# A change to a kernel

A Trainium2 kernel in raw Bass. Each change is traced through the code before it is run; then its result is given, and at the end why.

## The inputs

The reference program's inputs, by name, type and shape:

~~~text
x: float32 [4, 512, 256]
ctx_768: float32 [4, 64, 192]
L0_xattn_Wq: float32 [256, 256]
L0_xattn_bq: float32 [256]
L0_xattn_Wk: float32 [192, 256]
L0_xattn_bk: float32 [256]
L0_xattn_Wv: float32 [192, 256]
L0_xattn_bv: float32 [256]
L0_xattn_Wo: float32 [256, 256]
L0_xattn_bo: float32 [256]
L0_xattn_ln_g: float32 [256]
L0_xattn_ln_b: float32 [256]
L0_xattn_W1: float32 [256, 1024]
L0_xattn_b1: float32 [1024]
L0_xattn_W2: float32 [1024, 256]
L0_xattn_b2: float32 [256]
L1_xattn_Wq1: float32 [256, 1024]
L1_xattn_Wk1: float32 [256, 1024]
L1_xattn_Wv1: float32 [256, 1024]
L1_xattn_Wo1: float32 [1024, 256]
L1_xattn_bo1: float32 [256]
L1_xattn_Wq2: float32 [256, 1024]
L1_xattn_Wk2: float32 [192, 1024]
L1_xattn_Wv2: float32 [192, 1024]
L1_xattn_Wo2: float32 [1024, 256]
L1_xattn_bo2: float32 [256]
L1_xattn_Wp: float32 [256, 2048]
L1_xattn_bp: float32 [2048]
L1_xattn_Wf: float32 [1024, 256]
L1_xattn_bf: float32 [256]
L1_xattn_g1: float32 [256]
L1_xattn_b1: float32 [256]
L1_xattn_g2: float32 [256]
L1_xattn_b2: float32 [256]
L1_xattn_g3: float32 [256]
L1_xattn_b3: float32 [256]
L2_xattn_pre_w1: float32 [192, 256]
L2_xattn_pre_w2: float32 [256, 256]
L2_xattn_norm_w: float32 [4, 256]
L2_xattn_in_proj_w: float32 [4, 1024, 256]
L2_xattn_conv_w: float32 [4, 512, 4]
L2_xattn_conv_b: float32 [4, 512]
L2_xattn_x_proj_w: float32 [4, 48, 512]
L2_xattn_dt_proj_w: float32 [4, 512, 16]
L2_xattn_dt_proj_b: float32 [4, 512]
L2_xattn_A_log: float32 [4, 512, 16]
L2_xattn_D_param: float32 [4, 512]
L2_xattn_out_proj_w: float32 [4, 256, 512]
L2_xattn_final_norm_w: float32 [256]
L3_xattn_ln1_g: float32 [256]
L3_xattn_ln1_b: float32 [256]
L3_xattn_ln2_g: float32 [256]
L3_xattn_ln2_b: float32 [256]
L3_xattn_ln3_g: float32 [256]
L3_xattn_ln3_b: float32 [256]
L3_xattn_sa_wq: float32 [256, 256]
L3_xattn_sa_bq: float32 [256]
L3_xattn_sa_wk: float32 [256, 256]
L3_xattn_sa_bk: float32 [256]
L3_xattn_sa_wv: float32 [256, 256]
L3_xattn_sa_bv: float32 [256]
L3_xattn_sa_wo: float32 [256, 256]
L3_xattn_sa_bo: float32 [256]
L3_xattn_ca_wq: float32 [256, 256]
L3_xattn_ca_bq: float32 [256]
L3_xattn_ca_wk: float32 [256, 192]
L3_xattn_ca_bk: float32 [256]
L3_xattn_ca_wv: float32 [256, 192]
L3_xattn_ca_bv: float32 [256]
L3_xattn_ca_wo: float32 [256, 256]
L3_xattn_ca_bo: float32 [256]
L3_xattn_mlp_w1: float32 [1024, 256]
L3_xattn_mlp_b1: float32 [1024]
L3_xattn_mlp_w2: float32 [256, 1024]
L3_xattn_mlp_b2: float32 [256]
~~~

## The kernel

This version passes the check below. Parts that the changes do not touch are left out, as marked.

~~~python
import numpy as np
from contextlib import ExitStack
import concourse.bass as bass
from concourse import mybir
F32 = mybir.dt.float32
ALU = mybir.AluOpType
ACT = mybir.ActivationFunctionType
AX = mybir.AxisListType
P = 128
B = 4
T = 512
D = 256
# ... lines 13 to 20 left out
L = 4
DI = 512
NE = DI // P
DS = 16
DR = 16
S2 = KEYS + T
NX = DR + 2 * DS
BANK = 512
CHUNKS = [(0, 256), (256, 512), (768, 512), (1280, 512), (1792, 512)]
NI = len(CHUNKS)
ITEMS = L * NI
# ... lines 32 to 42 left out
    at, out = 0, {}
# ... lines 44 to 60 left out
V2, V2N = columns(("norm", 2), ("cw", NE * 4), ("cb", NE), ("dtb", NE), ("D", NE), ("A", NE * DS))
# ... lines 62 to 67 left out
def width(g):
    return CHUNKS[g % NI][1]
# ... lines 70 to 73 left out
def border(g):
    s, w = CHUNKS[g % NI]
    return next((b * S2 - s for b in range(1, B) if s < b * S2 < s + w), None)
# ... lines 77 to 81 left out
def written(g, e):
    return 16 * sum(len(pieces(i)) * (NE if i < g else e + 1) for i in range(g + 1))
def gathered(g, e):
    return 16 * sum(4 * len(pieces(i)) * sum(1 for f in range(NE) if f % 2 == e % 2 and (i < g or f <= e))
                    for i in range(g + 1))
def tiles_d(g):
    return list(range(width(g) // P // 2))
def tiles_p(g):
    return list(range(width(g) // P // 2, width(g) // P))
class Steps:
    def __init__(self, sem, known):
        self.sem, self.known, self.n, self.names = sem, known, 0, {}
    def step(self, name=None):
        self.n += 1
        if name is not None:
            assert name not in self.names, name
            self.names[name] = self.n
        return 1
    def at(self, name):
        return self.known.get(name, 1)
class Program:
    def __init__(self, sems, known):
        self.pe, self.act, self.dve, self.pool = (
            Steps(s, known.get(n, {})) for s, n in zip(sems, ("pe", "act", "dve", "pool")))
        self.where = {}
        self.known_where = known.get("where", {})
    def bank_of(self, job):
        return self.known_where.get(job, 0)
    def result(self):
        return {"pe": self.pe.names, "act": self.act.names, "dve": self.dve.names,
                "pool": self.pool.names, "where": self.where}
class Ring:
    def __init__(self, prog, view, slots):
        self.prog, self.view, self.slots, self.i, self.last = prog, view, slots, 0, [None] * len(slots)
    def take(self, job, steps, emptied):
        k = self.i % len(self.slots)
        self.i += 1
# ... lines 119 to 124 stand in the diff
        self.pairs, self.ends, self.closing = [], {}, {}
        for k, (heads, half, g, _) in enumerate(blocks):
            for i in range(0, len(heads), 2):
                for qt in (2 * half, 2 * half + 1):
                    self.pairs.append((k, i, qt))
            self.ends[len(self.pairs) - 1] = k
            self.closing[g] = k
        self.n = len(self.pairs)
    def unit(self, u):
        k, i, qt = self.pairs[u // 2]
        return self.blocks[k][0][i + u % 2], qt
    def block_of(self, u):
        return self.pairs[u // 2][0]
    def units_of(self, k):
        return [u for u in range(2 * self.n) if self.block_of(u) == k]
    def by_act(self, u):
        return bool(self.act_every) and u % self.act_every == self.act_every - 1
    def flipped(self, ptr, u):
        k, i, qt = self.pairs[u // 2]
        return ptr[k % 2][:, i + u % 2, :, (qt % 2) * P:(qt % 2 + 1) * P]
def build(nc, known, x_in, ctx_in, cst_in, w0_in, w1a_in, w1b_in, v0_in, w2_in, v2_in, w3_in, v3_in, out):
    found = {}
    stack = ExitStack()
    with stack:
        sem = lambda name: stack.enter_context(nc.semaphore(name))
        pe_done, act_done, dve_done, pool_done = (sem(n) for n in ("pe_done", "act_done", "dve_done", "pool_done"))
        engine_sems = (pe_done, act_done, dve_done, pool_done)
        const_loaded, w0_loaded, w1a_loaded, w1b_loaded, w3_loaded = (
            sem(n) for n in ("const_loaded", "w0_loaded", "w1a_loaded", "w1b_loaded", "w3_loaded"))
        x_loaded, x_stored, layer_loaded = sem("x_loaded"), sem("x_stored"), sem("layer_loaded")
        per_block = (*engine_sems, x_loaded, x_stored, layer_loaded)
# ... lines 156 to 160 left out
        def bank(i):
# ... lines 162 to 168 left out
        class Dense:
            def __init__(self, name, sb, heads):
                self.name = name
                self.count_anew()
                norm = sb("norm", [P, 2 * ND, T])
                self.dx = norm[:, 0:ND, :]
                self.sq = norm[:, ND:2 * ND, :]
                self.rs = sb("rs", [P, T])
                self.eps = sb("eps", [P, 1])
                self.ln = sb("ln", [P, ND, T])
                self.pr = sb("pr", [P, 6, T])
                self.ptr = tuple(t[:, :, :].rearrange("p a t -> p (a t)")[:, 0:heads * NT * 2 * P]
                                 .rearrange("p (h k t) -> p h k t", h=heads, k=NT)
                                 for t in (sb("ptr", [P, 2 * heads, T]),
                                           norm if heads == 2 else sb("ptr1", [P, 2 * heads, T])))
                self.mx = sb("mx", [P, 4, H // 2])
                self.sm = sb("sm", [P, 4, H // 2])
                self.ri = sb("ri", [P, 4, H // 2])
                self.nm, self.smh, self.rih = self.mx[:, 0, :], self.sm[:, 0, :], self.ri[:, 0, :]
            def count_anew(self):
                self.prog = prog = Program(engine_sems, known.get(self.name, {}))
                self.lin = Ring(prog, bank, [0, 1])
                self.scr = Ring(prog, bank, [2, 3, 4, 5])
                self.trn = Ring(prog, bank, [6, 7])
                return prog
            def pe_linear(self, pe, name, w, x, nk, tiles, of, width=T):
                p = self.prog
                for j in tiles:
                    b, emptied = self.lin.take(f"{name} {j}", of, f"{name} {j} out")
                    if emptied:
                        pe.wait_ge(*emptied)
                    for k in range(nk):
                        mm = nc.tensor.matmul(b[:, 0:width], w[:, k, j * P:(j + 1) * P], x[:, k, 0:width],
                                              start=k == 0, stop=k == nk - 1)
                    mm.then_inc(pe_done, p.pe.step(f"{name} {j}"))
            def full(self, job):
                return bank(self.prog.bank_of(job))
            def pe_norm(self, pe, name, x, ready, rms=False):
                p = self.prog
                if not rms:
                    pe.wait_ge(*ready)
                    b, emptied = self.lin.take(f"{name} mean", p.dve, f"{name} centred {ND - 1}")
# ... lines 211 to 215 left out
                b, emptied = self.lin.take(f"{name} var", p.act, f"{name} log")
# ... lines 217 to 222 left out
            def act_norm(self, act, name, src=None):
                p = self.prog
# ... lines 225 to 236 left out
            def dve_norm(self, dve, name, x, g, b):
                p = self.prog
# ... lines 239 to 252 left out
            def dve_residual(self, dve, name, x, bias):
                p = self.prog
# ... lines 255 to 259 left out
            def pe_mlp(self, pe, name, ready, w1, w2, hid):
                p = self.prog
# ... lines 262 to 265 left out
            def act_mlp(self, act, name, b1, hid):
                p = self.prog
# ... lines 268 to 273 left out
            def pe_cross(self, pe, name, q, kbd, vbd, wide_heads):
                p = self.prog
                units = self.cross_units()
                def scores(u):
                    qt, g = units[u]
                    b, emptied = self.scr.take(f"{name} s {u}", p.dve, f"{name} shifted {u}")
# ... lines 280 to 288 left out
                def flip(u):
                    b, emptied = self.trn.take(f"{name} t {u}", p.act, f"{name} flipped {u}")
# ... lines 291 to 303 left out
                if wide_heads:
                    for f in range(8):
                        b, emptied = self.lin.take(f"{name} o {f}", p.dve, f"{name} o {f} out")
# ... lines 307 to 310 left out
                else:
                    for g in range(2):
                        b, emptied = self.lin.take(f"{name} o {g}", p.dve, f"{name} o {g} out")
# ... lines 314 to 319 left out
            def dve_cross(self, dve, name):
                p = self.prog
# ... lines 322 to 348 left out
            def act_cross(self, act, name):
                p = self.prog
# ... lines 351 to 363 left out
            def pool_cross(self, pool, name):
                p = self.prog
# ... lines 366 to 370 left out
            def pe_self(self, pe, name, q, k_of, v_of, plan):
                p = self.prog
                banks = {}
                def scores(i):
                    found = [self.scr.take(f"{name} s {u}", p.act, f"{name} exp {u}") for u in (2 * i, 2 * i + 1)]
# ... lines 376 to 383 left out
                def flip(u):
                    of = p.act if plan.by_act(u) else p.dve
                    b, emptied = self.trn.take(f"{name} t {u}", of, f"{name} flipped {u}")
# ... lines 387 to 393 left out
                def weigh(k):
                    heads, half, g, opens = plan.blocks[k]
                    if opens:
                        banks[g], emptied = self.lin.take(f"{name} o {g}", p.dve, f"{name} o {g} out")
# ... lines 398 to 403 left out
                    for kt in range(NT):
                        for n, h in enumerate(heads):
                            values, rows, first, last = v_of(h, kt)
                            mm = nc.tensor.matmul(banks[g][rows, half * 2 * P:(half + 1) * 2 * P], values,
# ... lines 408 to 417 left out
            def dve_self(self, dve, name, plan, dst, bias=None):
                p = self.prog
# ... lines 420 to 444 left out
                for i in range(plan.n + 5):
# ... lines 446 to 458 left out
                    k = plan.ends.get(i - 4)
                    if k in plan.closing.values():
                        output(plan.blocks[k][2])
            def act_self(self, act, name, plan):
                p = self.prog
# ... lines 464 to 484 left out
            def pool_self(self, pool, name, plan):
                p = self.prog
# ... lines 487 to 491 left out
        with ExitStack() as mem:
            def sb(name, shape):
                return mem.enter_context(nc.sbuf_tensor(f"a_{name}", shape, F32))
# ... lines 495 to 533 left out
            for b in range(B):
                pr = st.count_anew()
                with nc.Block() as block:
# ... lines 537 to 547 left out
                    def _(pe):
# ... lines 549 to 551 left out
                        bk, emptied = st.lin.take("pre1", pr.act, "pre1 out")
# ... lines 553 to 560 left out
                        bk, emptied = st.lin.take("k0", pr.act, "k0 out")
# ... lines 562 to 569 left out
                        bk, emptied = st.lin.take("v0", pr.dve, "v0 out")
# ... lines 571 to 578 left out
                        bk, emptied = st.lin.take("pre2", pr.act, "pre2 out")
# ... lines 580 to 594 left out
                        st.pe_norm(pe, "n1", x, (dve_done, pr.dve.at("x0 sum")))
# ... lines 596 to 600 left out
                        for t in range(NT):
                            for c in range(2):
                                bk, emptied = st.lin.take(f"v1 {t} {c}", pr.dve, f"v1 {t} {c} out")
# ... lines 604 to 621 left out
                        bk, emptied = st.lin.take("k2", pr.act, "k2 out")
# ... lines 623 to 632 left out
                        for c in range(2):
                            bk, emptied = st.lin.take(f"v2 {c}", pr.dve, f"v2 {c} out")
# ... lines 635 to 703 left out
                    def _(dve):
# ... lines 705 to 736 left out
                        pr.dve.names["x0 sum"] = pr.dve.n
# ... lines 738 to 780 left out
        with ExitStack() as mem:
            def sb(name, shape):
                return mem.enter_context(nc.sbuf_tensor(f"m_{name}", shape, F32))
            b_written, b_loaded_0, b_loaded_1, wb_loaded = (
                sem(n) for n in ("b_written", "b_loaded_0", "b_loaded_1", "wb_loaded"))
            b_loaded = (b_loaded_0, b_loaded_1)
            rows = nc.dram_tensor("b_rows", (2, DS, BANK), F32, kind="Internal").ap()
            wa, wb = sb("wa", [P, W2A]), sb("wb", [P, W2N - W2A])
            va, am = sb("va", [P, 2, V2N]), sb("am", [P, 2, NE * DS])
            line = nc.dram_tensor("x_line", (NE, P, B * (CTX3 + S2)), F32, kind="Internal").ap()
            x_written, x_gathered_0, x_gathered_1, taps_loaded = (
                sem(n) for n in ("x_written", "x_gathered_0", "x_gathered_1", "taps_loaded"))
            x_gathered = (x_gathered_0, x_gathered_1)
            dcw = sb("dcw", [P, NE, 4, 32])
            cwt, cwr = sb("cwt", [P, 4, 4 * NE]), sb("cwr", [P, NE, 4])
            stack4 = sb("stack4", [P, 32])
            none = sb("none", [P, NE * B * CTX3])
            h = sb("h", [P, ND, B * S2])
            xc = sb("xc", [P, NE, BANK])
            xr = sb("xr", [P, 2, 4, BANK])
            xi = sb("xi", [P, 2, NE, BANK])
            zs = sb("zs", [P, 2, NE, BANK])
            dt = sb("dt", [P, 2, NE, BANK])
            us = sb("u", [P, 2, NE, BANK])
            bc = sb("bc", [P, 2, NT, NX])
            sq = sb("sq", [P, ND, BANK])
            xd = sb("xd", [NX, BANK])
            xn = sb("xn", [P, ND, BANK])
            bb = sb("bb", [P, 2, 4, BANK])
            db = sb("db", [P, 4, BANK])
            hh = sb("hh", [P, 2, NE, BANK])
            kept = sb("kept", [P, DS, NE])
            yt, yp = sb("yt", [P, 2, 2, DI]), sb("yp", [P, 2, DI])
            ys = sb("ys", [P, 2, DI])
            yg = sb("yg", [P, NE, BANK])
            eps2 = sb("eps", [P, 1])
            half_bias = sb("half_bias", [P, NE])
            DECAY, SUMS, TURN_D, TURN_P, SIDES = (0, 1, 2), (3, 4), 5, 6, (7,)
# ... lines 819 to 836 stand in the diff
                return next((i for i in range(g - 1, -1, -1) if k < len(tiles_p(i))), None)
            def neighbours(g):
                return (g - 1 if g else None), (g + 1 if g + 1 < ITEMS else None)
            with nc.Block() as block:
                @block.gpsimd
                def _(pool):
                    nc.gpsimd.memset(eps2[:, :], EPS).then_inc(pool_done, 1)
                    nc.gpsimd.memset(none[:, :], 0.0).then_inc(pool_done, 1)
                    nc.gpsimd.tensor_tensor(stack4[:, :], ident[:, 0:32], ident[:, 32:64], ALU.add).then_inc(pool_done, 1)
                    for k in (2, 3):
                        pool.wait_ge(pool_done, k + 1)
                        nc.gpsimd.tensor_tensor(stack4[:, :], stack4[:, :], ident[:, 32 * k:32 * k + 32], ALU.add)\
                            .then_inc(pool_done, 1)
                    pool.wait_ge(pool_done, 5)
                @block.sync
                def _(sp):
                    sp.wait_ge(pool_done, 2)
                    for e in range(NE):
                        sp.dma_start(line[e].rearrange("p (b s) -> p b s", b=B)[:, :, 0:CTX3],
                                     none[:, e * B * CTX3:(e + 1) * B * CTX3].rearrange("p (b s) -> p b s", b=B))\
                            .then_inc(x_stored, 16)
                    sp.wait_ge(x_stored, 16 * NE)
            end_of_block()
            with nc.Block() as block:
                @block.sync
                def _(sp):
                    def weights(layer):
                        sp.dma_start(wa[:, :], w2_in[layer][:, 0:W2A]).then_inc(layer_loaded, 16)
                        sp.dma_start(va[:, layer % 2, :], v2_in[layer]).then_inc(layer_loaded, 16)
                        if layer:
                            sp.wait_ge(dve_done, pr.dve.at(f"sorted {layer - 1}"))
# ... lines 868 to 884 left out
                    def chunk(g, c):
# ... lines 886 to 889 left out
                        w = width(g)
# ... lines 891 to 899 left out
                    def state_rows(g):
                        sp.wait_ge(act_done, pr.act.at(f"{g} xd"))
                        sp.dma_start(rows[g % 2][:, 0:width(g)], xd[DR:DR + DS, 0:width(g)]).then_inc(b_written, 16)
# ... lines 903 to 908 left out
                    for g in range(ITEMS):
                        layer, more = layer_of(g), g + 1 < ITEMS
# ... lines 911 to 928 left out
                    for i in range(B):
                        sp.wait_ge(dve_done, pr.dve.at(f"{ITEMS - NI + i + 1} h 1"))
# ... lines 931 to 936 left out
                    for s in b_loaded:
                        sp.wait_ge(s, 16 * 2 * ITEMS)
                @block.tensor
                def _(pe):
                    def product(job, of, emptied, pairs, first, end, w, m=P):
                        if first == 0:
                            _, freed = sides.take(job, of, emptied)
                            if freed:
                                pe.wait_ge(*freed)
                        n = len(pairs)
                        for k in range(first, end):
                            lhs, rhs = pairs[k]
                            mm = nc.tensor.matmul(full(job)[0:m, 0:w], lhs, rhs, start=k == 0, stop=k == n - 1)
                        if end == n:
                            mm.then_inc(pe_done, pr.pe.step(job))
                    def in_proj(g, j):
                        w = width(g)
# ... lines 954 to 959 left out
                    def conv(g, e):
                        w = width(g)
                        b, freed = sides.take(f"{g} conv {e}", pr.dve, f"{g} xi {e}")
                        if freed:
                            pe.wait_ge(*freed)
# ... lines 965 to 971 left out
                    def x_proj(g, first):
                        w = width(g)
# ... lines 974 to 978 left out
                    def dt_proj(g, e):
                        w = width(g)
# ... lines 981 to 984 left out
                    def turn_rows(g):
                        s, freed = sides.take(f"{g} bc", pr.dve, f"{g} bc out")
                        if freed:
                            pe.wait_ge(*freed)
                        for t in range(width(g) // P):
# ... lines 990 to 992 left out
                    def y_back(g, e):
                        s, freed = sides.take(f"{g} yf {e}", pr.dve, f"{g} yd {e}")
                        if freed:
                            pe.wait_ge(*freed)
                        if e == 0:
                            pe.wait_ge(dve_done, pr.dve.at(f"{g} y {LAST} {tiles_d(g)[-1]}"))
                            pe.wait_ge(act_done, pr.act.at(f"{g} sum {len(tiles_p(g)) - 1} out"))
# ... lines 1000 to 1004 left out
                    def out_proj(g, j, first):
                        w = width(g)
# ... lines 1007 to 1012 left out
                    def side(q, post, pre):
                        if pre is not None:
                            if q == VAR:
                                pe.wait_ge(act_done, pr.act.at(f"{pre} squares"))
                                product(f"{pre} var", pr.dve, f"{pre} xn",
                                        [(mean_w, sq[:, j, 0:width(pre)]) for j in range(ND)], 0, ND, width(pre))
                            for j in range(NE):
                                if q == IN[j]:
                                    in_proj(pre, j)
                                if q == Z[j]:
                                    in_proj(pre, NE + j)
                                if q == CONV[j]:
                                    conv(pre, j)
                                if q == DTP + 2 * j:
                                    dt_proj(pre, j)
                            if q in (XD, XD + 1):
                                x_proj(pre, 2 * (q - XD))
                            if q == BCT:
                                turn_rows(pre)
                        if post is not None:
                            for e in range(NE):
                                if q == YF[e]:
                                    y_back(post, e)
                            for j in range(ND):
                                for half in range(2):
                                    if q == OUT[j] + half:
                                        out_proj(post, j, 2 * half)
                    def turn(g, n, t):
                        if t in tiles_d(g):
                            s, freed = turn_d.take(f"{g} ht {n} {t}", pr.dve, f"{g} y {n} {t}")
                        else:
                            s, freed = turn_p.take(f"{g} ht {n} {t}", pr.act, f"{g} ys {n} {t}")
                        if t == 0:
                            pe.wait_ge(dve_done, pr.dve.at(f"{g} scan {n} {NE - 1}"))
                        if freed:
                            pe.wait_ge(*freed)
                        for e in range(NE):
                            mm = nc.tensor.transpose(s[:, e * P:(e + 1) * P], hh[:, n % 2, e, t * P:(t + 1) * P], ident)
# ... lines 1051 to 1056 stand in the diff
                            .then_inc(pe_done, pr.pe.step(f"{g} sum {n} {k}"))
                    def outputs(g, n, e):
                        d, p = tiles_d(g), tiles_p(g)
                        if e == 0:
                            turn(g, n, d[0])
                            turn(g, n, p[0])
                        if e == 2 and len(d) > 1:
                            turn(g, n, p[1])
                            turn(g, n, d[1])
# ... lines 1066 to 1076 stand in the diff
                                add(*earlier, 1)
                            side(NE * n + e, *neighbours(g))
                        before, earlier = (g, n), before
                    for e in range(NE):
                        outputs(*before, e)
# ... lines 1082 to 1087 stand in the diff
                def _(act):
                    def decay(u):
                        g, n, e = units[u]
                        w = width(g)
                        if n == 0:
                            if e == 0:
                                act.wait_ge(act_done, pr.act.at(f"{g} dt"))
                            if border(g) is not None:
                                act.wait_ge(pool_done, pr.pool.at(f"{g} cut"))
                            if g % NI == 0 and e == 0:
                                act.wait_ge(pool_done, pr.pool.at(f"rates {layer_of(g)}"))
                        if u >= len(DECAY):
                            i, m, f = units[u - len(DECAY)]
                            act.wait_ge(dve_done, pr.dve.at(f"{i} scan {m} {f}"))
                        nc.scalar.activation(bank(DECAY[u % len(DECAY)])[:, 0:w], dt[:, g % 2, e, 0:w], ACT.Exp,
                                             scale=am[:, layer_of(g) % 2, e * DS + n:e * DS + n + 1])\
                            .then_inc(act_done, pr.act.step(f"{g} da {n} {e}"))
                    def scaled(g, n, k):
                        t = tiles_p(g)[k]
                        if n:
                            act.wait_ge(pe_done, pr.pe.at(f"{g} sum {n - 1} {k}"))
                        elif before_in_bank(g, k) is not None:
                            act.wait_ge(pe_done, pr.pe.at(f"{before_in_bank(g, k)} sum {LAST} {k}"))
                        act.wait_ge(pe_done, pr.pe.at(f"{g} ht {n} {t}"))
                        nc.scalar.activation(ys[:, k, :], bank(TURN_P), ACT.Identity,
                                             scale=bc[:, g % 2, t, DR + DS + n:DR + DS + n + 1], bias=0.0)\
                            .then_inc(act_done, pr.act.step(f"{g} ys {n} {t}"))
                    def keep(g, n):
                        if last_of(g):
                            return
                        act.wait_ge(dve_done, pr.dve.at(f"{g} scan {n} {NE - 1}"))
                        nc.scalar.activation(kept[:, n, :].unsqueeze(2), hh[:, n % 2, :, width(g) - 1:width(g)], ACT.Copy)\
                            .then_inc(act_done, pr.act.step(f"{g} keep {n}"))
                    def side(q, post, pre):
                        if post is not None:
                            for k in range(len(tiles_p(post))):
                                if q == 4 + 2 * k:
                                    act.wait_ge(pe_done, pr.pe.at(f"{post} sum {LAST} {k}"))
                                    if post:
                                        act.wait_ge(pe_done, pr.pe.at(f"{post - 1} yf {NE - 1}"))
                                    nc.scalar.activation(yp[:, k, :], bank(SUMS[k]), ACT.Copy)\
                                        .then_inc(act_done, pr.act.step(f"{post} sum {k} out"))
                        if pre is not None:
                            prepare(q, pre, width(pre))
                    def prepare(q, g, w):
# ... lines 1133 to 1149 left out
                        for j in range(NE):
                            if q == IN[j] + 1:
# ... lines 1152 to 1165 left out
                                    .then_inc(act_done, pr.act.step(f"{g} conv {j} out"))
                                act.wait_ge(act_done, pr.act.n)
                                nc.scalar.activation(s, xi[:, g % 2, j, 0:w], ACT.Tanh)\
                                    .then_inc(act_done, pr.act.step(f"{g} tanh {j}"))
                            if q == DTP + 2 * j + 1:
                                act.wait_ge(pe_done, pr.pe.at(f"{g} dt {j}"))
                                if j == 0 and g >= 2:
                                    act.wait_ge(pool_done, pr.pool.at(f"{g - 2} u {NE - 1}"))
                                nc.scalar.activation(dt[:, g % 2, j, 0:w], full(f"{g} dt {j}")[:, 0:w], ACT.Identity,
                                                     bias=vec2(g, "dtb", j))\
                                    .then_inc(act_done, pr.act.step(f"{g} dt {j} in"))
                            if q == Z[j] + 1:
                                if j == 0 and g >= 2:
                                    act.wait_ge(pool_done, pr.pool.at(f"{g - 2} yg {NE - 1}"))
                                act.wait_ge(pe_done, pr.pe.at(f"{g} in {NE + j}"))
                                nc.scalar.activation(zs[:, g % 2, j, 0:w], full(f"{g} in {NE + j}")[:, 0:w], ACT.Tanh, scale=0.5)\
                                    .then_inc(act_done, pr.act.step(f"{g} in {NE + j} out"))
                        if q == SOFT:
                            act.wait_ge(act_done, pr.act.at(f"{g} dt {NE - 1} in"))
                            nc.scalar.activation(dt[:, g % 2, :, 0:w], dt[:, g % 2, :, 0:w], ACT.Softplus)\
                                .then_inc(act_done, pr.act.step(f"{g} dt"))
                        if q == XD + 2:
                            act.wait_ge(pe_done, pr.pe.at(f"{g} xd"))
                            if g:
                                act.wait_ge(pe_done, pr.pe.at(f"{g - 1} bc"))
                                act.wait_ge(b_written, 16 * g)
                            nc.scalar.activation(xd[:, 0:w], full(f"{g} xd")[0:NX, 0:w], ACT.Copy)\
                                .then_inc(act_done, pr.act.step(f"{g} xd"))
                        if q == 20 and g % NI == 0:
                            act.wait_ge(layer_loaded, 32 * (layer_of(g) + 1))
                            nc.scalar.activation(am[:, layer_of(g) % 2, :],
# ... lines 1197 to 1203 stand in the diff
                    before = None
                    for g, n in steps:
                        for e in range(NE):
                            u = NE * (DS * g + n) + e + 2
                            if u < len(units):
                                decay(u)
                            if before and e == 1:
                                scaled(*before, 0)
                            if before and e == 2:
                                keep(*before)
                            if before and e == 3 and len(tiles_p(before[0])) > 1:
                                scaled(*before, 1)
                            side(NE * n + e, *neighbours(g))
                        before = (g, n)
                    for k in range(len(tiles_p(before[0]))):
                        scaled(*before, k)
                    for q in range(NE * DS):
                        side(q, ITEMS - 1, None)
                @block.vector
                def _(dve):
                    def side(q, post, pre):
                        if post is not None:
                            w, at = width(post), start_of(post)
                            for e in range(NE):
                                if q == YF[e] + 1:
                                    s = full(f"{post} yf {e}")[:, 0:w]
                                    if (e, post > 0) == (0, True):
                                        dve.wait_ge(pe_done, pr.pe.at(f"{post - 1} out 1"))
                                    dve.wait_ge(pe_done, pr.pe.at(f"{post} yf {e}"))
                                    nc.vector.scalar_tensor_tensor(yg[:, e, 0:w], xi[:, post % 2, e, 0:w],
                                                                   vec2(post, "D", e), s, ALU.mult, ALU.add)\
                                        .then_inc(dve_done, pr.dve.step(f"{post} yd {e}"))
                            for j in range(ND):
                                if q == OUT[j] + 2:
# ... lines 1238 to 1240 left out
                        if pre is not None:
                            prepare(q, pre, width(pre))
                    def prepare(q, g, w):
# ... lines 1244 to 1263 left out
                        for e in range(NE):
# ... lines 1265 to 1269 left out
                            if q == Z[e] + 2:
# ... lines 1271 to 1274 left out
                        if q == BCT + 1:
                            n = w // P
                            dve.wait_ge(pe_done, pr.pe.at(f"{g} bc"))
                            nc.vector.tensor_copy(bc[:, g % 2, 0:n, :],
                                                  full(f"{g} bc")[:, 0:n * NX].rearrange("p (i c) -> p i c", i=n))\
                                .then_inc(dve_done, pr.dve.step(f"{g} bc out"))
                    def scan(g, n, e):
                        w, u = width(g), NE * (DS * g + n) + e
                        dve.wait_ge(act_done, pr.act.at(f"{g} da {n} {e}"))
                        dve.wait_ge(pool_done, pr.pool.at(f"{g} db {n} {e}"))
                        if e == 0:
                            if DS * g + n >= 2:
                                i, m = divmod(DS * g + n - 2, DS)
                                dve.wait_ge(pe_done, pr.pe.at(last_turn(i, m)))
                                if not last_of(i):
                                    dve.wait_ge(act_done, pr.act.at(f"{i} keep {m}"))
                            if g % NI:
                                dve.wait_ge(act_done, pr.act.at(f"{g - 1} keep {n}"))
                        nc.vector.tensor_tensor_scan(hh[:, n % 2, e, 0:w], bank(DECAY[u % len(DECAY)])[:, 0:w],
                                                     db[:, u % 4, 0:w], kept[:, n, e:e + 1] if g % NI else 0.0,
                                                     ALU.mult, ALU.add)\
                            .then_inc(dve_done, pr.dve.step(f"{g} scan {n} {e}"))
                    def add(g, n, t):
                        y, c = yt[:, g % 2, t, :], bc[:, g % 2, t, DR + DS + n:DR + DS + n + 1]
                        dve.wait_ge(pe_done, pr.pe.at(f"{g} ht {n} {t}"))
                        if n == 0:
                            nc.vector.tensor_scalar(y, bank(TURN_D), c, None, ALU.mult)\
                                .then_inc(dve_done, pr.dve.step(f"{g} y {n} {t}"))
                        else:
                            dve.wait_ge(dve_done, pr.dve.at(f"{g} y {n - 1} {t}"))
                            nc.vector.scalar_tensor_tensor(y, bank(TURN_D), c, y, ALU.mult, ALU.add)\
                                .then_inc(dve_done, pr.dve.step(f"{g} y {n} {t}"))
# ... lines 1307 to 1313 stand in the diff
                        for e in range(NE):
                            scan(g, n, e)
                            if before:
                                adds(*before, e)
                            side(NE * n + e, *neighbours(g))
                        before = (g, n)
                    for e in range(NE):
                        adds(*before, e)
                    for q in range(NE * DS):
                        side(q, ITEMS - 1, None)
                @block.gpsimd
                def _(pool):
                    def state_input(u):
                        g, n, e = units[u]
                        w, at = width(g), 4 * g + n // 4
                        if e == 0 and n % 4 == 0:
                            pool.wait_ge(b_loaded[at % 2], 16 * (at // 2 + 1))
                        if n == 0:
                            pool.wait_ge(pool_done, pr.pool.at(f"{g} u {e}"))
                        if u >= 4:
                            i, m, f = units[u - 4]
                            pool.wait_ge(dve_done, pr.dve.at(f"{i} scan {m} {f}"))
                        nc.gpsimd.tensor_tensor(db[:, u % 4, 0:w], us[:, g % 2, e, 0:w], bb[:, at % 2, n % 4, 0:w],
                                                ALU.mult).then_inc(pool_done, pr.pool.step(f"{g} db {n} {e}"))
                    def rates(layer):
                        pool.wait_ge(act_done, pr.act.at(f"rates {layer}"))
                        nc.gpsimd.tensor_scalar(am[:, layer % 2, :], am[:, layer % 2, :], -1.0, -SLOWEST,
                                                ALU.mult, ALU.min).then_inc(pool_done, pr.pool.step(f"rates {layer}"))
                    def taps(g):
                        layer = layer_of(g)
                        pool.wait_ge(dve_done, pr.dve.at(f"sorted {layer}"))
# ... lines 1345 to 1350 left out
                        for e in range(NE):
                            for j in range(4):
                                nc.gpsimd.tensor_scalar(dcw[:, e, j, :], stack4[:, :], cwr[:, e, j:j + 1], 1.0,
                                                        ALU.mult, ALU.mult)\
                                    .then_inc(pool_done, pr.pool.step(f"taps {layer}" if (e, j) == (NE - 1, 3) else None))
                    def side(q, post, pre):
                        if post is not None:
                            w = width(post)
                            for e in range(NE):
                                if q == YF[e] + 2:
                                    pool.wait_ge(dve_done, pr.dve.at(f"{post} yd {e}"))
                                    nc.gpsimd.tensor_tensor(yg[:, e, 0:w], yg[:, e, 0:w], zs[:, post % 2, e, 0:w],
                                                            ALU.mult).then_inc(pool_done, pr.pool.step(f"{post} yg {e}"))
                        if pre is not None:
                            prepare(q, pre)
                    def prepare(q, g):
                        w = width(g)
                        if g % NI == 0 and q == 9:
                            taps(g)
                        for e in range(NE):
                            if q == SOFT + 3 + 2 * e:
                                if e == 0:
                                    pool.wait_ge(act_done, pr.act.at(f"{g} dt"))
                                    pool.wait_ge(dve_done, pr.dve.at(f"{g} xi {NE - 1}"))
                                nc.gpsimd.tensor_tensor(us[:, g % 2, e, 0:w], dt[:, g % 2, e, 0:w],
                                                        xi[:, g % 2, e, 0:w], ALU.mult)\
                                    .then_inc(pool_done, pr.pool.step(f"{g} u {e}"))
                        if q == 30 and g % NI == 0:
                            rates(layer_of(g))
                        if q == SOFT + 10 and border(g) is not None:
                            b = border(g)
# ... lines 1382 to 1388 stand in the diff
                    for g, n in steps:
                        for e in range(NE):
                            u = NE * (DS * g + n) + e + 3
                            if u < len(units):
                                state_input(u)
                            side(NE * n + e, *neighbours(g))
                    for q in range(NE * DS):
                        side(q, ITEMS - 1, None)
            found["m"] = pr.result()
            end_of_block()
        with ExitStack() as mem:
            def sb(name, shape):
                return mem.enter_context(nc.sbuf_tensor(f"c_{name}", shape, F32))
            w3, v3 = sb("w3", [P, W3N]), sb("v3", [P, V3N])
            x = sb("x", [P, ND, T])
            cx = sb("ctx", [P, 2, P])
            ksb = sb("ksb", [P, 2, KEYS])
            hid = sb("hid", [P, 8, T])
            q3 = sb("q3", [P, ND, T])
            k3 = sb("k3", [P, 2, ND, T])
            v3s = sb("v3s", [P, NT, 2, 8 * 144])
            o3 = sb("o3", [P, ND, T])
            kbd3 = sb("kbd3", [P, 2, T])
            vbd3 = sb("vbd3", [P, 2, 4, P])
            st = Dense("c", sb, 4)
            plan3 = SelfPlan([(tuple(8 * g + odd + 2 * i for i in range(4)), half, g, (half, odd) == (0, 0))
                              for g in range(2) for half in range(2) for odd in range(2)], 4)
            st.pt = sb("pt", [P, 2, 4, T])
            def mat3(name, k=2, n=D):
                return w3[:, W3[name]:W3[name] + k * n].rearrange("p (k n) -> p k n", k=k)
            def vec3(name, n=2):
# ... lines 1420 to 1431 left out
            for b in range(B):
                pr = st.count_anew()
                with nc.Block() as block:
# ... lines 1435 to 1443 left out
                    def _(pe):
# ... lines 1445 to 1447 left out
                        bk, emptied = st.lin.take("k4", pr.act, "k4 out")
# ... lines 1449 to 1457 left out
                        bk, emptied = st.lin.take("v4", pr.dve, "v4 out")
# ... lines 1459 to 1468 left out
                        for t in range(NT):
                            bk, emptied = st.lin.take(f"v3 {t}", pr.act, f"v3 {t} out")
# ... lines 1471 to 1633 left out
~~~

## The check

Each version is built for the chip and then run in the instruction-level simulator with its race detector on. The run must end, and the outputs must be finite and agree with the reference within bounds. A version can fail by a data race, a semaphore race, a deadlock, NaN or inf, wrong values, a read of memory that it has not written, or a refusal by the build. The simulator fills memory that was never written with NaN and refuses most reads of bytes that still belong to an earlier tile.

## Change 1, to the kernel above

~~~diff
--- before.py
+++ after.py
@@ -119,6 +119,25 @@
         freed, self.last[k] = self.last[k], (steps.sem, steps.at(emptied))
         self.prog.where[job] = self.slots[k]
         return self.view(self.slots[k]), freed
+class SideBanks:
+    def __init__(self, prog, view, home):
+        self.prog, self.view, self.home, self.lent, self.emptied = prog, view, home, (), {}
+        self.order = []
+    def lend(self, banks, emptied):
+        for b in banks:
+            self.emptied[b] = emptied
+            if b in self.order:
+                self.order.remove(b)
+        self.lent = tuple(banks)
+    def take(self, job, steps, emptied):
+        fresh = [b for b in (*self.home, *self.lent) if b not in self.order]
+        k = fresh[0] if fresh else next(b for b in self.order if b in self.home or b in self.lent)
+        if k in self.order:
+            self.order.remove(k)
+        self.order.append(k)
+        freed, self.emptied[k] = self.emptied.get(k), (steps.sem, steps.at(emptied))
+        self.prog.where[job] = k
+        return self.view(k), freed
 class SelfPlan:
     def __init__(self, blocks, act_every=0):
         self.blocks, self.act_every = blocks, act_every
@@ -819,18 +838,22 @@
             LAST = DS - 1
             VAR, IN, YF, CONV, XD = 1, (6, 8, 10, 12), (14, 16, 18, 20), (22, 25, 28, 31), 34
             DTP, BCT, SOFT, OUT, Z = 37, 45, 45, (58, 61), (46, 49, 52, 55)
+            SPARE_SUM = 8
             def mat2(name, k, n):
                 t, at = (wa, W2[name]) if W2[name] < W2A else (wb, W2[name] - W2A)
                 return t[:, at:at + k * n].rearrange("p (k n) -> p k n", k=k)
             def vec2(g, name, i):
                 return va[:, layer_of(g) % 2, V2[name] + i:V2[name] + i + 1]
             pr = Program(engine_sems, known.get("m", {}))
-            sides = Ring(pr, bank, list(SIDES))
+            sides = SideBanks(pr, bank, SIDES)
             turn_d, turn_p = Ring(pr, bank, [TURN_D]), Ring(pr, bank, [TURN_P])
             units = [(g, n, e) for g in range(ITEMS) for n in range(DS) for e in range(NE)]
             steps = [(g, n) for g in range(ITEMS) for n in range(DS)]
             def full(job):
                 return bank(pr.bank_of(job))
+            first_z, past_z = Z[0] - 1, Z[-1] + 3
+            alone = [*range(0, IN[-1] + 2), *range(first_z, past_z), *range(IN[-1] + 2, first_z),
+                     *range(past_z, NE * DS)]
             def last_turn(g, n):
                 return f"{g} ht {n} {(tiles_d(g) if width(g) > 2 * P else tiles_p(g))[-1]}"
             def before_in_bank(g, k):
@@ -1051,6 +1074,8 @@
                         mm.then_inc(pe_done, pr.pe.step(f"{g} ht {n} {t}"))
                     def add(g, n, k):
                         pe.wait_ge(act_done, pr.act.at(f"{g} ys {n} {tiles_p(g)[k]}"))
+                        if n == 0 and k == 1 and width(g - 1) == 2 * P:
+                            pe.wait_ge(*sides.emptied[SUMS[1]])
                         if n == 0 and before_in_bank(g, k) is not None:
                             pe.wait_ge(act_done, pr.act.at(f"{before_in_bank(g, k)} sum {k} out"))
                         nc.tensor.matmul(bank(SUMS[k]), ident, ys[:, k, :], start=n == 0, stop=n == LAST)\
@@ -1066,11 +1091,20 @@
                         if e == 3:
                             add(g, n, 0)
                     pe.wait_ge(x_loaded, 16 * B)
-                    for q in range(NE * DS):
+                    spare = (*SUMS, TURN_D, TURN_P)
+                    sides.lend(spare, None)
+                    for q in alone:
                         side(q, None, 0)
+                    sides.lent = ()
+                    for b in spare:
+                        pe.wait_ge(*sides.emptied[b])
                     before = earlier = None
                     for g, n in steps:
                         for e in range(NE):
+                            if width(g) == 2 * P and NE * n + e == SPARE_SUM:
+                                sides.lend(SUMS[1:], (act_done, pr.act.at(f"{g - 1} sum 1 out")) if g else None)
+                            if width(g) > 2 * P and n == 0 and e == 0:
+                                sides.lent = ()
                             if before:
                                 outputs(*before, e)
                             if earlier and e == 1 and len(tiles_p(earlier[0])) > 1:
@@ -1082,6 +1116,7 @@
                         if e == 1:
                             add(*earlier, 1)
                     add(*before, 1)
+                    sides.lend(DECAY, (dve_done, pr.dve.at(f"{ITEMS - 1} scan {LAST} {NE - 1}")))
                     for q in range(NE * DS):
                         side(q, ITEMS - 1, None)
                 @block.scalar
@@ -1197,7 +1232,7 @@
                                                  va[:, layer_of(g) % 2, V2["A"]:V2["A"] + NE * DS], ACT.Exp)\
                                 .then_inc(act_done, pr.act.step(f"rates {layer_of(g)}"))
                     act.wait_ge(x_loaded, 16 * B)
-                    for q in range(NE * DS):
+                    for q in alone:
                         side(q, None, 0)
                     decay(0)
                     decay(1)
@@ -1307,7 +1342,7 @@
                     def adds(g, n, e):
                         if e % 2 and e // 2 < len(tiles_d(g)):
                             add(g, n, tiles_d(g)[e // 2])
-                    for q in range(NE * DS):
+                    for q in alone:
                         side(q, None, 0)
                     before = None
                     for g, n in steps:
@@ -1382,7 +1417,7 @@
                             pool.wait_ge(pool_done, pr.pool.at(f"{g} u {NE - 1}"))
                             nc.gpsimd.memset(dt[:, g % 2, :, b:b + 1], FORGET)\
                                 .then_inc(pool_done, pr.pool.step(f"{g} cut"))
-                    for q in range(NE * DS):
+                    for q in alone:
                         side(q, None, 0)
                     for u in range(3):
                         state_input(u)
~~~

### Trace

1. The diff, hunk by hunk.
- Class `SideBanks`: a bank picker with `home`, `lent`, `emptied` and an `order` list, replacing `Ring` for side jobs.
- Constants: `SPARE_SUM = 8`; `sides = SideBanks(pr, bank, SIDES)` with home bank 7; the list `alone`, a reordering of q = 0..63 for the prologue of item 0.
- PE `add`: one extra wait on `sides.emptied[SUMS[1]]` (bank 4) for n = 0, k = 1 after a 256-wide item.
- PE main: banks 3, 4, 5, 6 lent for the prologue, waits on their last readers afterwards, bank 4 lent during narrow items, banks 0, 1, 2 lent in the tail.
- ACT, DVE and Pool prologues: `range(NE * DS)` becomes `alone`.

2. `SideBanks.take`, by hand. In the prologue home is (7,) and lent is (3, 4, 5, 6). The first five jobs are fresh: var takes 7 at q = 1, and the four in_proj jobs at q = 6, 8, 10, 12 take 3, 4, 5, 6, if each takes one bank as its job names suggest (lines 954 to 959 are left out). `self.emptied.get(k)` is None for each, since `lend(spare, None)` stored None and 7 has no key. The sixth job takes `order[0]`, bank 7, and gets the wait on its emptying step `0 xn`. The choice is made while building, and `where[job]` records it for readers that use `full(job)`. The picker itself is consistent.

3. Are the prologue's loans returned before sums and turns use those banks? After the loop stand `sides.lent = ()` and `for b in spare: pe.wait_ge(*sides.emptied[b])`. Each of 3 to 6 has been taken, so the entry is a tuple and not None. PE alone writes first into those banks in the main loop, and it has waited for the last reader of each. That closes the return of the loans.

4. The loan of bank 4. Item 0 has width 256, so `tiles_p(0)` has one tile and `SUMS[1]` is idle in it. At q = 8 of g = 0, `lend(SUMS[1:], None)` removes 4 from `order`, so it becomes fresh, with None as its wait. Its prologue reader was waited for in step 3. For g = 5 the entry is `4 sum 1 out`, which ACT issues in its side at q = 4 + 2 = 6 with post = 4, ahead of q = 8. The extra wait in `add` fires at g = 1, n = 0, k = 1, as `width(0) == 2 * P`; by then side jobs after q = 8 have taken bank 4, so the entry is a tuple. For g = 0, `width(-1)` is CHUNKS[19 % 5], 512, and no wait is asked. No fault shows here.

5. The tail loan: `lend(DECAY, (dve_done, ... scan 15 3))` for the last item. The readers of banks 0 to 2 are the scans, which DVE issues in order, and the wait names the last one. ACT's writes precede those scans through `da`. This loan is covered.

6. Now `alone`, with numbers. `IN[-1] + 2` is 14, so the first range is 0..13. `first_z = Z[0] - 1` is 45. `past_z = Z[-1] + 3` is 58. The order is therefore 0..13, 45..57, 14..44, 58..63. Each q appears once (14 + 13 + 31 + 6 = 64), so no job is lost. The question is whether 45..57 holds only z work. The constants say `DTP, BCT, SOFT, OUT, Z = 37, 45, 45, (58, 61), (46, 49, 52, 55)`. Both BCT and SOFT equal 45, so they sit inside the block that now runs ahead of 14..44.

7. ACT at q = 45, g = 0. The code is `if q == SOFT: act.wait_ge(act_done, pr.act.at(f"{g} dt {NE - 1} in"))`. The step `0 dt 3 in` is issued by ACT at q = DTP + 2*3 + 1 = 44. In the old order 44 came just before 45, so the wait was met by ACT's own earlier instruction. In `alone`, 44 lies in the third range, after 45..57.

 Could another engine raise `act_done` to that count? Every printed increment of `act_done` hangs on an ACT instruction through `pr.act.step`, and `at` gives the number of the named step in ACT's own issue order. Steps such as the conv outputs at q from 23, `0 xd` at 36 and `0 dt 0 in` to `0 dt 3 in` at 38 to 44 are all issued behind this wait. The count needed is higher than all that ACT has issued before it. ACT's stream is in order (the Trainium skill's page "PSUM — Partial Sum Buffer" calls its queue strict FIFO, and a wait holds what follows it). ACT waits for an instruction that stands behind its own wait. Nothing can meet it.

8. Does the first build pass hide this? `at` returns 1 for unknown names, but the recorded names feed the real build through `known`, where the count is the true one. The wait stands in the program that is run.

9. The other engines in the same block. DVE at q = 46 (`BCT + 1`) waits for `0 bc` from PE. Pool at q = 48 (`SOFT + 3`) waits for `0 dt` from ACT and for `0 xi 3` from DVE; `0 dt` is the Softplus that stands behind ACT's stuck wait, so Pool stops too. PE at q = 45 calls `turn_rows(0)`, which reads `xd`, written by ACT only at q = 36 and so after the block.

10. Is `turn_rows` held by a wait for `0 xd`? Its body (lines 990 to 992) and `dt_proj` (lines 981 to 984) are left out, so where that wait stands is not printed. If it is in `turn_rows`, PE also stops, since `0 xd` needs `x_proj` at q = 34 of PE's own stream, later in `alone`. If it is not there, PE transposes bytes of `xd` that no ACT step has written in this block, which would be an unwritten or stale read before the run comes to rest. That second fault is only possible; the stop of ACT is certain either way.

11. Could a build check refuse the code first? The names are each stepped once, no shape changes, and no new operand is introduced beyond bank views already in use: side outputs of at most 512 fp32 columns fill one bank. No refusal shows.

12. Weighing. Bank lending holds up on the printed lines. The reordered prologue moves q = 45 ahead of 14..44, and ACT then waits for `0 dt 3 in`, which it would issue only later itself. This holds on every schedule. An early read of `xd` by PE is the runner-up, resting on unseen lines. The forecast is a hang in the prologue of the Mamba block.

Verdict before the run: it deadlocks (chance of passing: 3 in 100).

### Result

The version deadlocked.

~~~text
DeadlockException: Deadlock detected!
simulate(): machine quiescent with 20 timeline(s) still parked — deadlock:
  core 0 I-10376: parked on SemWait { wait: SyncWait { sync_type: semaphore, id: 100, ant_name: Some("pe_done"), wait_mode: sem_ge_imm, wait_value: Some(12), wait_reg: None }, receive_overhead_ns: 0 }
  core 0 I-11529: parked on SemWait { wait: SyncWait { sync_type: semaphore, id: 102, ant_name: Some("dve_done"), wait_mode: sem_ge_imm, wait_value: Some(8), wait_reg: None }, receive_overhead_ns: 12 }
  core 0 I-20917: parked on SemWait { wait: SyncWait { sync_type: semaphore, id: 101, ant_name: Some("act_done"), wait_mode: sem_ge_imm, wait_value: Some(27), wait_reg: None }, receive_overhead_ns: 8 }
  core 0 I-27159: parked on SemWait { wait: SyncWait { sync_type: semaphore, id: 101, ant_name: Some("act_done"), wait_mode: sem_ge_imm, wait_value: Some(10), wait_reg: None }, receive_overhead_ns: 7 }
[cut]
~~~

## Trying a fix

Steps 7 and 9 found it: I-20917, act_done 27, is likely ACT's wait for `0 dt 3 in`. Z's slots overlap BCT, SOFT and Pool's `u` slots, so here each engine advances only its own z work, starting at `Z[0]`, `Z[0] + 1` or `Z[0] + 2`; Pool has none.

~~~diff
--- before.py
+++ after.py
@@ -852,7 +852,8 @@
             def full(job):
                 return bank(pr.bank_of(job))
-            first_z, past_z = Z[0] - 1, Z[-1] + 3
-            alone = [*range(0, IN[-1] + 2), *range(first_z, past_z), *range(IN[-1] + 2, first_z),
-                     *range(past_z, NE * DS)]
+            past_z = Z[-1] + 3
+            def alone(first_z):
+                return [*range(0, IN[-1] + 2), *range(first_z, past_z), *range(IN[-1] + 2, first_z),
+                        *range(past_z, NE * DS)]
             def last_turn(g, n):
                 return f"{g} ht {n} {(tiles_d(g) if width(g) > 2 * P else tiles_p(g))[-1]}"
@@ -1094,5 +1095,5 @@
                     spare = (*SUMS, TURN_D, TURN_P)
                     sides.lend(spare, None)
-                    for q in alone:
+                    for q in alone(Z[0]):
                         side(q, None, 0)
                     sides.lent = ()
@@ -1233,5 +1234,5 @@
                                 .then_inc(act_done, pr.act.step(f"rates {layer_of(g)}"))
                     act.wait_ge(x_loaded, 16 * B)
-                    for q in alone:
+                    for q in alone(Z[0] + 1):
                         side(q, None, 0)
                     decay(0)
@@ -1343,5 +1344,5 @@
                         if e % 2 and e // 2 < len(tiles_d(g)):
                             add(g, n, tiles_d(g)[e // 2])
-                    for q in alone:
+                    for q in alone(Z[0] + 2):
                         side(q, None, 0)
                     before = None
@@ -1418,5 +1419,5 @@
                             nc.gpsimd.memset(dt[:, g % 2, :, b:b + 1], FORGET)\
                                 .then_inc(pool_done, pr.pool.step(f"{g} cut"))
-                    for q in alone:
+                    for q in range(NE * DS):
                         side(q, None, 0)
                     for u in range(3):
~~~

PE keeps `turn_rows` at 45 behind the dt products, ACT keeps Softplus behind `0 dt 3 in`, DVE keeps slot 46 behind 14 to 45, and Pool reaches its `u` steps after its earlier work. The z jobs still run early in matching order on PE, ACT and DVE. Every spare bank is still taken before its return wait. The remaining risk is a left-out line that relies on the old z order, or a bank loan fault hidden so far. Chance of passing: 84 in 100.

The patched version passed the check.

The run confirms that the deadlock is gone and that the rest passes; no hunk was run alone, Pool's included, and the patched version was not run on a chip. It cures the fault, giving up only Pool's reordering. "Z's slots overlap BCT, SOFT" is wrong for both constants: each is 45, which came in through `Z[0] - 1`. Of item 0's other work, only DVE's slot `BCT + 1`, 46, and Pool's `u` slots fall among the z slots. Nor must ACT begin at 47, as no printed ACT work stands at 46. The try also rests on left-out lines, since not every wait and read of the moved slots is printed.

## Why change 1 failed

The rule comes from the code: `pr.act.at(...)` is a count in ACT's own issue order, and every printed increment of `act_done` is ACT's, so ACT's wait for a count that it reaches only behind that wait can never be met. Before the change, `range(NE * DS)` kept 44 ahead of 45 on ACT, and the conv, xd and dt slots ahead of `BCT + 1` on DVE and of Pool's `u` slots.

The other parked waits fit, though the message names no engine. From ACT's `0 in 4 out` to `0 dt 3 in` lie three z outputs, one rates, eight conv and tanh steps, one xd and four dt steps: 17, exactly 27 − 10. So `act_done` 10 is probably DVE at q = 48 waiting for the first z output. `dve_done` 8 is then likely PE wanting the bank DVE has not emptied, and `pe_done` 12 the sync queue waiting for `0 conv 1`.

A chip would hang as well, since ACT's queue is strict FIFO.

The trace in hindsight. Step 7 decided it: ACT waits for a step standing behind its own wait.

Step 10's doubt is likely settled. If `act_done` 10 is DVE at q = 48, DVE had passed `0 bc` at q = 46, so PE turned `xd` before `0 xd` was written, and `turn_rows` held no effective wait. The patched version puts `turn_rows`, at q = 45, behind PE's own `dt_proj` slots from 37 again; the wait for `0 xd` probably stands there (lines 981 to 984 are left out), since slot numbers alone order no two engines. No run shows it by itself.

Step 2 (lines 954 to 959), the read of `xd` in step 9 (990 to 992), step 10 (981 to 984, 990 to 992) and the "q from 23" of step 7 rested on left-out lines.

To carry over. When a per-engine schedule of numbered slots is reordered, list every action whose slot falls in the moved range, including those keyed by offsets such as `BCT + 1`, and check that each wait on an engine's own semaphore still names a step issued earlier on that engine. Check also that the waits between engines close no cycle, and that each read which relied on a wait in an earlier slot still comes after that wait.
